# Embedding gathers tracked and throttled in pairs, and the order of two Vector-engine steps around the second block of the interaction stage

A Trainium2 kernel in raw Bass, reviewed for correctness before it was run.

## The reference

~~~python
import numpy as np
import jax
import jax.numpy as jnp
def _softmax(x, axis=-1):
    return jax.nn.softmax(x, axis=axis)
def _gelu(x):
    return jax.nn.gelu(x, approximate=True)
def _silu(x):
    return jax.nn.silu(x)
def _sigmoid(x):
    return jax.nn.sigmoid(x)
def _layernorm(x, axis=-1, eps=1e-05):
    m = jnp.mean(x, axis=axis, keepdims=True)
    v = jnp.var(x, axis=axis, keepdims=True)
    return (x - m) / jnp.sqrt(v + eps)
def _scatter_add(tgt, idx, src, axis=0):
    return tgt.at[idx].add(src)
def _segment_sum(src, seg, n):
    return jax.ops.segment_sum(src, seg, n)
kernel_name = 'mk_dlrm_tower_d1_rec_r8_e07e4a'
def setup_inputs(seed: int=0):
    np.random.seed(seed)
    _w = jnp.asarray
    def _rec_inputs():
        import jax
        import jax.numpy as jnp
        _tk = jax.random.key(seed)
        dense_ctx = jax.random.normal(jax.random.fold_in(_tk, 190), (512, 16), jnp.float32)
        ids = jnp.stack([jax.random.randint(jax.random.fold_in(_tk, 200 + f), (512,), 0, v, jnp.int32) for f, v in enumerate([1250, 12500, 1250, 1250, 1000, 1000, 1000, 12500, 12500, 125000, 1000, 1250, 12500, 12500, 1000, 1250, 12500, 1250, 1000, 1250, 12500, 12500, 1000, 1000, 1000, 1250, 1250])], axis=1)
        tbl_0 = 0.05 * jax.random.normal(jax.random.fold_in(_tk, 500 + 0), (1250, 128), jnp.float32)
        tbl_1 = 0.05 * jax.random.normal(jax.random.fold_in(_tk, 500 + 1), (12500, 128), jnp.float32)
        tbl_2 = 0.05 * jax.random.normal(jax.random.fold_in(_tk, 500 + 2), (1250, 128), jnp.float32)
        tbl_3 = 0.05 * jax.random.normal(jax.random.fold_in(_tk, 500 + 3), (1250, 128), jnp.float32)
        tbl_4 = 0.05 * jax.random.normal(jax.random.fold_in(_tk, 500 + 4), (1000, 128), jnp.float32)
        tbl_5 = 0.05 * jax.random.normal(jax.random.fold_in(_tk, 500 + 5), (1000, 128), jnp.float32)
        tbl_6 = 0.05 * jax.random.normal(jax.random.fold_in(_tk, 500 + 6), (1000, 128), jnp.float32)
        tbl_7 = 0.05 * jax.random.normal(jax.random.fold_in(_tk, 500 + 7), (12500, 128), jnp.float32)
        tbl_8 = 0.05 * jax.random.normal(jax.random.fold_in(_tk, 500 + 8), (12500, 128), jnp.float32)
        tbl_9 = 0.05 * jax.random.normal(jax.random.fold_in(_tk, 500 + 9), (125000, 128), jnp.float32)
        tbl_10 = 0.05 * jax.random.normal(jax.random.fold_in(_tk, 500 + 10), (1000, 128), jnp.float32)
        tbl_11 = 0.05 * jax.random.normal(jax.random.fold_in(_tk, 500 + 11), (1250, 128), jnp.float32)
        tbl_12 = 0.05 * jax.random.normal(jax.random.fold_in(_tk, 500 + 12), (12500, 128), jnp.float32)
        tbl_13 = 0.05 * jax.random.normal(jax.random.fold_in(_tk, 500 + 13), (12500, 128), jnp.float32)
        tbl_14 = 0.05 * jax.random.normal(jax.random.fold_in(_tk, 500 + 14), (1000, 128), jnp.float32)
        tbl_15 = 0.05 * jax.random.normal(jax.random.fold_in(_tk, 500 + 15), (1250, 128), jnp.float32)
        tbl_16 = 0.05 * jax.random.normal(jax.random.fold_in(_tk, 500 + 16), (12500, 128), jnp.float32)
        tbl_17 = 0.05 * jax.random.normal(jax.random.fold_in(_tk, 500 + 17), (1250, 128), jnp.float32)
        tbl_18 = 0.05 * jax.random.normal(jax.random.fold_in(_tk, 500 + 18), (1000, 128), jnp.float32)
        tbl_19 = 0.05 * jax.random.normal(jax.random.fold_in(_tk, 500 + 19), (1250, 128), jnp.float32)
        tbl_20 = 0.05 * jax.random.normal(jax.random.fold_in(_tk, 500 + 20), (12500, 128), jnp.float32)
        tbl_21 = 0.05 * jax.random.normal(jax.random.fold_in(_tk, 500 + 21), (12500, 128), jnp.float32)
        tbl_22 = 0.05 * jax.random.normal(jax.random.fold_in(_tk, 500 + 22), (1000, 128), jnp.float32)
        tbl_23 = 0.05 * jax.random.normal(jax.random.fold_in(_tk, 500 + 23), (1000, 128), jnp.float32)
        tbl_24 = 0.05 * jax.random.normal(jax.random.fold_in(_tk, 500 + 24), (1000, 128), jnp.float32)
        tbl_25 = 0.05 * jax.random.normal(jax.random.fold_in(_tk, 500 + 25), (1250, 128), jnp.float32)
        tbl_26 = 0.05 * jax.random.normal(jax.random.fold_in(_tk, 500 + 26), (1250, 128), jnp.float32)
        _rk = jax.random.fold_in(_tk, 7)
        W_top1 = 0.0521996 * jax.random.normal(jax.random.fold_in(_tk, 801), (367, 512), jnp.float32)
        W_top2 = 0.0441942 * jax.random.normal(jax.random.fold_in(_tk, 802), (512, 256), jnp.float32)
        W_top3 = 0.0625 * jax.random.normal(jax.random.fold_in(_tk, 803), (256, 1), jnp.float32)
        b_top1 = jnp.zeros((512,), jnp.float32)
        b_top2 = jnp.zeros((256,), jnp.float32)
        return (dense_ctx, ids, tbl_0, tbl_1, tbl_2, tbl_3, tbl_4, tbl_5, tbl_6, tbl_7, tbl_8, tbl_9, tbl_10, tbl_11, tbl_12, tbl_13, tbl_14, tbl_15, tbl_16, tbl_17, tbl_18, tbl_19, tbl_20, tbl_21, tbl_22, tbl_23, tbl_24, tbl_25, tbl_26, W_top1, b_top1, W_top2, b_top2, W_top3)
    dense_ctx, ids, tbl_0, tbl_1, tbl_2, tbl_3, tbl_4, tbl_5, tbl_6, tbl_7, tbl_8, tbl_9, tbl_10, tbl_11, tbl_12, tbl_13, tbl_14, tbl_15, tbl_16, tbl_17, tbl_18, tbl_19, tbl_20, tbl_21, tbl_22, tbl_23, tbl_24, tbl_25, tbl_26, W_top1, b_top1, W_top2, b_top2, W_top3 = _rec_inputs()
    def _L0_rec_setup():
        import jax, jax.numpy as jnp
        import numpy as np
        key = jax.random.key(seed)
        B, F, D = (2048, 27, 128)
        inputs = jax.random.normal(key, (B, F, D), dtype=jnp.float32)
        return {'inputs': inputs, 'num_feas': F}
    _L0_rec_all = _L0_rec_setup()
    _L0_rec_in = {k: v for k, v in _L0_rec_all.items() if k in ()}
    del _L0_rec_all
    return {'dense_ctx': dense_ctx, 'ids': ids, 'tbl_0': tbl_0, 'tbl_1': tbl_1, 'tbl_2': tbl_2, 'tbl_3': tbl_3, 'tbl_4': tbl_4, 'tbl_5': tbl_5, 'tbl_6': tbl_6, 'tbl_7': tbl_7, 'tbl_8': tbl_8, 'tbl_9': tbl_9, 'tbl_10': tbl_10, 'tbl_11': tbl_11, 'tbl_12': tbl_12, 'tbl_13': tbl_13, 'tbl_14': tbl_14, 'tbl_15': tbl_15, 'tbl_16': tbl_16, 'tbl_17': tbl_17, 'tbl_18': tbl_18, 'tbl_19': tbl_19, 'tbl_20': tbl_20, 'tbl_21': tbl_21, 'tbl_22': tbl_22, 'tbl_23': tbl_23, 'tbl_24': tbl_24, 'tbl_25': tbl_25, 'tbl_26': tbl_26, 'W_top1': W_top1, 'b_top1': b_top1, 'W_top2': W_top2, 'b_top2': b_top2, 'W_top3': W_top3}
def reference(dense_ctx, ids, tbl_0, tbl_1, tbl_2, tbl_3, tbl_4, tbl_5, tbl_6, tbl_7, tbl_8, tbl_9, tbl_10, tbl_11, tbl_12, tbl_13, tbl_14, tbl_15, tbl_16, tbl_17, tbl_18, tbl_19, tbl_20, tbl_21, tbl_22, tbl_23, tbl_24, tbl_25, tbl_26, W_top1, b_top1, W_top2, b_top2, W_top3):
    import jax
    import jax.numpy as jnp
    def _L0_rec_ref(inputs, num_feas):
        import jax, jax.numpy as jnp
        import numpy as np
        dot_products = jnp.einsum('bnd,bmd->bnm', inputs, inputs)
        r, c = np.tril_indices(num_feas, k=-1)
        flat_interactions = dot_products[:, c, r]
        return flat_interactions
    e = jnp.stack([tbl_0[ids[:, 0]], tbl_1[ids[:, 1]], tbl_2[ids[:, 2]], tbl_3[ids[:, 3]], tbl_4[ids[:, 4]], tbl_5[ids[:, 5]], tbl_6[ids[:, 6]], tbl_7[ids[:, 7]], tbl_8[ids[:, 8]], tbl_9[ids[:, 9]], tbl_10[ids[:, 10]], tbl_11[ids[:, 11]], tbl_12[ids[:, 12]], tbl_13[ids[:, 13]], tbl_14[ids[:, 14]], tbl_15[ids[:, 15]], tbl_16[ids[:, 16]], tbl_17[ids[:, 17]], tbl_18[ids[:, 18]], tbl_19[ids[:, 19]], tbl_20[ids[:, 20]], tbl_21[ids[:, 21]], tbl_22[ids[:, 22]], tbl_23[ids[:, 23]], tbl_24[ids[:, 24]], tbl_25[ids[:, 25]], tbl_26[ids[:, 26]]], axis=1)
    z = _L0_rec_ref(e, 27)
    z = z.reshape(z.shape[0], -1)
    h = jnp.concatenate([z, dense_ctx], axis=1)
    h = jnp.maximum(h @ W_top1 + b_top1, 0.0)
    h = jnp.maximum(h @ W_top2 + b_top2, 0.0)
    y = h @ W_top3
    return y
_drawn_inputs = setup_inputs
def setup_inputs(seed=0):
    import zlib
    import numpy as np
    out = dict(_drawn_inputs(seed))
    spreads = {'b_top1': (0.0, 0.1), 'b_top2': (0.0, 0.1)}
    factors = {}
    for name, (base, spread) in spreads.items():
        noise = np.random.default_rng([zlib.crc32(name.encode()), seed]).standard_normal(out[name].shape)
        drawn = base * np.exp(spread * noise) if base else spread * noise
        out[name] = jnp.asarray(drawn.astype(out[name].dtype))
    for name, factor in factors.items():
        out[name] = (out[name] * factor).astype(out[name].dtype)
    return out
~~~

## The kernel before

This version passed the check below.

~~~python
import numpy as np
import concourse.bass as bass
from concourse import mybir
from contextlib import ExitStack
B = 512
F = 27
D = 128
ND = 16
H1, H2 = 512, 256
P = 128
T = B // P
SLOT = 32
GS = P // SLOT
GROUPS = P // GS
UNIT = 8
GB = 3
HS = 2
HM = HS * SLOT
HN = HS * F
UNITS = GROUPS // UNIT
BANK = 512
HALF = (F - 1) // 2
MERGED = HALF + 1
TURNED = HALF * SLOT
ROWS = HALF * F + HALF
KC = 3
KL = ROWS - (KC - 1) * P
assert 0 < KL and KL + ND <= P
CR = 125
CA = CR // 16 * 16
ROWS_OH = {4: 1000, 5: 1000, 6: 1000, 0: 1250, 10: 1000, 14: 1000, 18: 1000, 2: 1250, 22: 1000, 23: 1000, 24: 1000}
ONEHOT = list(ROWS_OH)
X = len(ONEHOT)
CHS = [r // CR for r in ROWS_OH.values()]
CHM = max(CHS)
KINDS = sorted(set(CHS))
ACT_CS = [1 if ch == KINDS[0] else 2 for ch in CHS]
DVE_CS = [ch - a for ch, a in zip(CHS, ACT_CS)]
NT = 4
GATHERED = [f for f in range(F) if f not in ONEHOT]
NG = len(GATHERED)
ORDER = ONEHOT + GATHERED
TRANS = 4
TG = [(a, min(a + TRANS, NG)) for a in range(0, NG, TRANS)]
NTG = len(TG)
EB = 3
MC = H1 // P
MC2 = H2 // P
WARM = 11
TURN_BUSY = 2
BETWEEN = [0, 1, 1, 0, 1, 1, 1, 1, 1, 1, 1]
EARLY_TR = sum(BETWEEN)
assert len(BETWEEN) == X
def fill_order():
    groups = [("tr", t, g) for t in range(T) for g in range(NTG)]
    order = []
    for n in range(X):
        order.append(("oh", n))
        order += groups[:BETWEEN[n]]
        groups = groups[BETWEEN[n]:]
    return order + groups
def tower(nc, ids, ids_t, dense_t, tbls, w1, w2, cols, pick, y):
    fp32, i32 = mybir.dt.float32, mybir.dt.int32
    ALU = mybir.AluOpType
    ACT = mybir.ActivationFunctionType
    FILLS = fill_order()
    FILL_NO = {w: i for i, w in enumerate(FILLS)}
    EARLY = FILLS[:X + EARLY_TR]
    def bank(i):
        return i % 4 if i < len(EARLY) else i % 2
    def before(i):
        return next((j for j in range(i - 1, -1, -1) if bank(j) == bank(i)), None)
    def taker(i):
        return "act" if i < len(EARLY) or i % 2 else "dve"
    def taken_of(i):
        return sum(taker(j) == taker(i) for j in range(i + 1))
    with ExitStack() as ctx:
        def sb(name, shape, dt=fp32):
            return ctx.enter_context(nc.sbuf_tensor(name, shape, dt))
        def pb(name, shape):
            return ctx.enter_context(nc.psum_tensor(name, shape, fp32))
        def sem(name):
            return ctx.enter_context(nc.semaphore(name))
        ids_sb = sb("ids_sb", [P, T, F], i32)
        ids_bc = sb("ids_bc", [P, NT, B], i32)
        table = sb("table", [CR, NT, CHM * D])
        onehot = sb("onehot", [CR, 2, CHM, B])
        row_int = sb("row_int", [P, len(KINDS), CHM], i32)
        row_nos = sb("row_nos", [P, len(KINDS), CHM])
        emb = sb("emb", [P, EB, NG, D])
        embT = sb("embT", [P, T, P, SLOT])
        ident = sb("ident", [P, P])
        prod = sb("prod", [P, 2, GROUPS, MERGED])
        pairs = sb("pairs", [P, 2, TURNED])
        pairsT = sb("pairsT", [P, T, KC, P])
        pick_sb = sb("pick_sb", [P, 3, MERGED], i32)
        w1_sb = sb("w1_sb", [P, KC, H1])
        w2_sb = sb("w2_sb", [P, MC, H2])
        cols_sb = sb("cols_sb", [P, MC + 2 * MC2])
        b1_sb = cols_sb[:, 0:MC]
        b2_sb = cols_sb[:, MC:MC + MC2]
        w3_sb = cols_sb[:, MC + MC2:MC + 2 * MC2]
        h1 = sb("h1", [P, MC, P])
        h2 = sb("h2", [P, MC2, P])
        y_sb = sb("y_sb", [1, B])
        fill = pb("fill", [P, 4, BANK])
        gram = [pb(f"gram{i}", [P, BANK]) for i in range(GB)]
        gram = [g[:, 0:UNIT * HN].rearrange("p (g j) -> p g j", j=HN) for g in gram]
        layer = [fill[:, 2 + i, :] for i in range(2)]
        sums3 = pb("sums3", [1, P])[:]
        ids_in = sem("ids_in")
        idsbc_in = [sem(f"idsbc_in{n}") for n in range(X)]
        table_in = [sem(f"table_in{n}") for n in range(X)]
        w_in = sem("w_in")
        gathered = [[sem(f"gathered{t}_{g}") for g in range(NTG)] for t in range(T)]
        row_made = sem("row_made")
        row_ready = sem("row_ready")
        ident_zero = sem("ident_zero")
        ident_ready = sem("ident_ready")
        zeros_ready = sem("zeros_ready")
        onehot_v = sem("onehot_v")
        distance_ready = sem("distance_ready")
        onehot_a = sem("onehot_a")
        filled = sem("filled")
        taken_v = sem("taken_v")
        taken_a = sem("taken_a")
        gram_ready = sem("gram_ready")
        prod_a = sem("prod_a")
        merged = sem("merged")
        columns_ready = sem("columns_ready")
        pairs_ready = sem("pairs_ready")
        turned = sem("turned")
        pairsT_a = sem("pairsT_a")
        pairsT_v = sem("pairsT_v")
        layer1_ready = sem("layer1_ready")
        h1_a = sem("h1_a")
        h1_v = sem("h1_v")
        layer2_ready = sem("layer2_ready")
        h2_a = sem("h2_a")
        h2_v = sem("h2_v")
        layer3_ready = sem("layer3_ready")
        y_ready = sem("y_ready")
        y_out = sem("y_out")
        block = ctx.enter_context(nc.Block())
        @block.sync
        def _(sp):
            def load_onehot(n):
                f = ONEHOT[n]
                if n >= NT:
                    sp.wait_ge(filled, FILL_NO[("oh", n - NT)] + 1)
                sp.dma_start(ids_bc[:, n % NT, :], ids_t[f:f + 1, :].broadcast_to([P, B])).then_inc(idsbc_in[n], 16)
                rows = tbls[f].rearrange("(p c) d -> p (c d)", c=CHS[n])
                size = CHS[n] * D
                sp.dma_start(table[0:CA, n % NT, 0:size], rows[0:CA]).then_inc(table_in[n], 16)
                sp.dma_start(table[CA:CR, n % NT, 0:size], rows[CA:CR]).then_inc(table_in[n], 16)
            sp.dma_start(ids_sb[:], ids.rearrange("(t p) f -> p t f", p=P)).then_inc(ids_in, 16)
            for n in range(NT):
                load_onehot(n)
            sp.dma_start(w1_sb[:], w1).then_inc(w_in, 16)
            sp.dma_start(w2_sb[:], w2.rearrange("(c p) n -> p c n", p=P)).then_inc(w_in, 16)
            sp.dma_start(cols_sb[:], cols).then_inc(w_in, 16)
            sp.dma_start(pick_sb[:], pick).then_inc(w_in, 16)
            sp.dma_start(pairsT[KL:KL + ND, :, KC - 1, :], dense_t.rearrange("n (t b) -> n t b", t=T)).then_inc(w_in, 16)
            for n in range(NT, X):
                load_onehot(n)
            sp.wait_ge(y_ready, T)
            sp.dma_start(y, y_sb[:, :]).then_inc(y_out, 16)
            sp.wait_ge(y_out, 16)
        @block.gpsimd
        def _(pool):
            for k, ch in enumerate(KINDS):
                nc.gpsimd.iota(row_int[:, k, :], pattern=[[1, CHM]], base=0, channel_multiplier=ch).then_inc(row_made, 1)
            nc.gpsimd.memset(ident[:], 0.0).then_inc(ident_zero, 1)
            pool.wait_ge(ident_zero, 1)
            nc.gpsimd.affine_select(out=ident[:], in_=ident[:], compare_op=ALU.not_equal, fill=1.0, base=0,
                                    pattern=[[-1, P]], channel_multiplier=1).then_inc(ident_ready, 1)
            pool.wait_ge(ids_in, 16)
            for t in range(T):
                for g, (a, e) in enumerate(TG):
                    if t >= EB:
                        pool.wait_ge(filled, FILL_NO[("tr", t - EB, g)] + 1)
                    for n in range(a, e):
                        f = GATHERED[n]
                        nc.gpsimd.indirect_dma_start(
                            out=emb[:, t % EB, n, :], out_offset=None, in_=tbls[f],
                            in_offset=bass.IndirectOffsetOnAxis(ap=ids_sb[:, t, f:f + 1], axis=0),
                        ).then_inc(gathered[t][g], 16)
        def row_no(n, c):
            k = KINDS.index(CHS[n])
            return row_nos[0:CR, k, c:c + 1]
        def take_fill(eng, copy, taken, what):
            i = FILL_NO[what]
            eng.wait_ge(filled, i + 1)
            if what[0] == "oh":
                copy(embT[:, :, :, what[1]].rearrange("p t b -> p (t b)"), fill[:, bank(i), :]).then_inc(taken, 1)
            else:
                _, t, g = what
                a, e = TG[g]
                copy(embT[:, t, :, X + a:X + e],
                     fill[:, bank(i), 0:(e - a) * P].rearrange("p (n b) -> p b n", b=P)).then_inc(taken, 1)
        @block.vector
        def _(dve):
            def make_onehot(n):
                if n >= 2:
                    dve.wait_ge(filled, FILL_NO[("oh", n - 2)] + 1)
                dve.wait_ge(idsbc_in[n], 16)
                for c in range(DVE_CS[n]):
                    nc.vector.tensor_scalar(onehot[:, n % 2, c, :], ids_bc[0:CR, n % NT, :], row_no(n, c),
                                            None, ALU.is_equal).then_inc(onehot_v, 1)
            def take_transposes(*groups):
                for t, g in groups:
                    if taker(FILL_NO[("tr", t, g)]) == "dve":
                        take_fill(dve, nc.vector.tensor_copy, taken_v, ("tr", t, g))
            def take_products(t, u):
                i = t * UNITS + u
                dve.wait_ge(prod_a, i + 1)
                for k, col in enumerate((HALF, F, F + HALF)):
                    if k > 0:
                        dve.wait_ge(merged, 3 * i + k)
                    nc.vector.copy_predicated(prod[:, t % 2, u * UNIT:(u + 1) * UNIT, :],
                                              pick_sb[:, k, :].unsqueeze(1).broadcast_to([P, UNIT, MERGED]),
                                              gram[i % GB][:, :, col:col + MERGED]).then_inc(merged, 1)
            def turn(t):
                dve.wait_ge(merged, 3 * UNITS * (t + 1))
                if t >= 2:
                    dve.wait_ge(turned, t - 1)
                by_column = prod[:, t % 2, :, :].rearrange("p g c -> p c g")
                nc.vector.transpose(pairs[:, t % 2, :].rearrange("p (i c) -> p c i", c=HALF),
                                    by_column[:, 0:HALF, :]).then_inc(columns_ready, 1)
                dve.wait_ge(columns_ready, t + 1)
                nc.vector.transpose(pairs[:, t % 2, HALF * F:HALF * F + SLOT],
                                    by_column[:, HALF, :]).then_inc(pairs_ready, 1)
            def take_turned(t):
                dve.wait_ge(turned, t + 1)
                nc.vector.tensor_copy(pairsT[0:KL, t, KC - 1, :], layer[1][0:KL, 0:P]).then_inc(pairsT_v, 1)
            def take_layer1(t):
                dve.wait_ge(layer1_ready, 2 * t + 2)
                if t > 0:
                    dve.wait_ge(layer2_ready, 2 * t)
                for m in (2, 3):
                    nc.vector.tensor_scalar(h1[:, m, :], layer[1][:, (m - 2) * P:(m - 1) * P], b1_sb[:, m:m + 1],
                                            0.0, ALU.add, ALU.max).then_inc(h1_v, 1)
            def take_layer2(t):
                dve.wait_ge(layer2_ready, 2 * t + 2)
                if t > 0:
                    dve.wait_ge(layer3_ready, t)
                nc.vector.tensor_scalar(h2[:, 1, :], layer[1][:, 0:P], b2_sb[:, 1:2], 0.0, ALU.add,
                                        ALU.max).then_inc(h2_v, 1)
            def take_layer3(t):
                dve.wait_ge(layer3_ready, t + 1)
                nc.vector.tensor_copy(y_sb[:, t * P:(t + 1) * P].rearrange("o (g s) -> o s g", s=GS),
                                      sums3.rearrange("o (s g) -> o s g", s=GS)).then_inc(y_ready, 1)
            nc.vector.memset(embT[:, :, :, F:SLOT].rearrange("p t b s -> p (t b) s"), 0.0).then_inc(zeros_ready, 1)
            dve.wait_ge(row_made, len(KINDS))
            nc.vector.tensor_copy(row_nos[:], row_int[:]).then_inc(row_ready, 1)
            dve.wait_ge(row_ready, 1)
            for n in range(X):
                make_onehot(n)
            dve.wait_ge(w_in, 80)
            dve.wait_ge(zeros_ready, 1)
            for u in range(UNITS):
                take_products(0, u)
            turn(0)
            for u in range(UNITS):
                take_products(1, u)
            turn(1)
            take_turned(0)
            take_layer1(0)
            take_transposes((2, 1))
            take_layer2(0)
            take_transposes((2, 2))
            take_turned(1)
            take_layer3(0)
            take_layer1(1)
            take_transposes((2, 3))
            take_layer2(1)
            take_layer3(1)
            for u in range(UNITS):
                take_products(2, u)
            turn(2)
            take_transposes((3, 0))
            take_turned(2)
            take_transposes((3, 1))
            take_layer1(2)
            take_transposes((3, 2))
            take_layer2(2)
            take_layer3(2)
            take_transposes((3, 3))
            for u in range(UNITS):
                take_products(3, u)
            turn(3)
            take_turned(3)
            take_layer1(3)
            take_layer2(3)
            take_layer3(3)
        @block.scalar
        def _(act):
            def take_transposes(*groups):
                for t, g in groups:
                    if taker(FILL_NO[("tr", t, g)]) == "act":
                        take_fill(act, nc.scalar.copy, taken_a, ("tr", t, g))
            def take_products(t, u):
                i = t * UNITS + u
                act.wait_ge(gram_ready, i + 1)
                if t >= 2 and u == 0:
                    act.wait_ge(pairs_ready, t - 1)
                nc.scalar.copy(prod[:, t % 2, u * UNIT:(u + 1) * UNIT, :],
                               gram[i % GB][:, :, 0:MERGED]).then_inc(prod_a, 1)
            def take_turned(t):
                act.wait_ge(turned, t + 1)
                nc.scalar.copy(pairsT[:, t, 0:2, :],
                               layer[0][:, 0:2 * P].rearrange("p (k b) -> p k b", k=2)).then_inc(pairsT_a, 1)
            def take_layer1(t):
                act.wait_ge(layer1_ready, 2 * t + 1)
                if t > 0:
                    act.wait_ge(layer2_ready, 2 * t)
                for m in (0, 1):
                    nc.scalar.activation(h1[:, m, :], layer[0][:, m * P:(m + 1) * P], ACT.Relu,
                                         bias=b1_sb[:, m:m + 1]).then_inc(h1_a, 1)
            def take_layer2(t):
                act.wait_ge(layer2_ready, 2 * t + 1)
                if t > 0:
                    act.wait_ge(layer3_ready, t)
                nc.scalar.activation(h2[:, 0, :], layer[0][:, 0:P], ACT.Relu, bias=b2_sb[:, 0:1]).then_inc(h2_a, 1)
            def onehot_chunk(n):
                if n >= 2:
                    act.wait_ge(filled, FILL_NO[("oh", n - 2)] + 1)
                act.wait_ge(idsbc_in[n], 16)
                for c in range(DVE_CS[n], CHS[n]):
                    nc.scalar.activation(onehot[:, n % 2, c, :], ids_bc[0:CR, n % NT, :], ACT.Abs, bias=row_no(n, c),
                                         scale=-1.0).then_inc(distance_ready, 1)
                for c in range(DVE_CS[n], CHS[n]):
                    act.wait_ge(distance_ready, sum(ACT_CS[:n]) + c - DVE_CS[n] + 1)
                    chunk = onehot[:, n % 2, c, :]
                    nc.scalar.activation(chunk, chunk, ACT.Relu, bias=1.0, scale=-1.0).then_inc(onehot_a, 1)
            act.wait_ge(row_ready, 1)
            onehot_chunk(0)
            onehot_chunk(1)
            act.wait_ge(zeros_ready, 1)
            for what in EARLY:
                take_fill(act, nc.scalar.copy, taken_a, what)
                if what[0] == "oh" and what[1] + 2 < X:
                    onehot_chunk(what[1] + 2)
            act.wait_ge(w_in, 80)
            act.wait_ge(zeros_ready, 1)
            for u in range(UNITS):
                take_products(0, u)
            for u in range(UNITS):
                take_products(1, u)
            take_turned(0)
            take_layer1(0)
            take_transposes((2, 1))
            take_layer2(0)
            take_transposes((2, 2))
            take_turned(1)
            take_layer1(1)
            take_transposes((2, 3))
            take_layer2(1)
            for u in range(UNITS):
                take_products(2, u)
            take_transposes((3, 0))
            take_turned(2)
            take_transposes((3, 1))
            take_layer1(2)
            take_transposes((3, 2))
            take_layer2(2)
            take_transposes((3, 3))
            for u in range(UNITS):
                take_products(3, u)
            take_turned(3)
            take_layer1(3)
            take_layer2(3)
        @block.tensor
        def _(pe):
            def bank_free(i):
                j = before(i)
                if j is not None:
                    pe.wait_ge(taken_v if taker(j) == "dve" else taken_a, taken_of(j))
            def one_hot(n):
                i = FILL_NO[("oh", n)]
                bank_free(i)
                ch = CHS[n]
                pe.wait_ge(table_in[n], 32)
                for c in range(ch):
                    if c >= DVE_CS[n]:
                        pe.wait_ge(onehot_a, sum(ACT_CS[:n]) + c - DVE_CS[n] + 1)
                    else:
                        pe.wait_ge(onehot_v, sum(DVE_CS[:n]) + c + 1)
                    last = nc.tensor.matmul(fill[:, bank(i), :], table[:, n % NT, c * D:(c + 1) * D],
                                            onehot[:, n % 2, c, :], start=(c == 0), stop=(c == ch - 1))
                last.then_inc(filled, 1)
            def transposes(t, g):
                i = FILL_NO[("tr", t, g)]
                bank_free(i)
                a, e = TG[g]
                pe.wait_ge(gathered[t][g], 16 * (e - a))
                for n in range(a, e):
                    last = nc.tensor.transpose(fill[:, bank(i), (n - a) * P:(n - a + 1) * P], emb[:, t % EB, n, :],
                                               ident[:])
                last.then_inc(filled, 1)
            def products(t, u):
                i = t * UNITS + u
                if u == 0:
                    last_fill = max(FILL_NO[("tr", t, NTG - 1)], FILL_NO[("oh", X - 1)])
                    for j in (last_fill - 1, last_fill):
                        pe.wait_ge(taken_v if taker(j) == "dve" else taken_a, taken_of(j))
                if i >= GB:
                    pe.wait_ge(merged, 3 * (i - GB + 1))
                for g in range(UNIT):
                    for h in range(GS // HS):
                        b = (u * UNIT + g) * GS + HS * h
                        pair = embT[:, t, b:b + HS, :]
                        last = nc.tensor.matmul(gram[i % GB][HM * h:HM * (h + 1), g, :],
                                                pair.rearrange("p b s -> p (b s)"), pair[:, :, 0:F],
                                                start=True, stop=True)
                last.then_inc(gram_ready, 1)
            def turn(t):
                pe.wait_ge(pairs_ready, t + 1)
                if t == 0:
                    pe.wait_ge(taken_a, len(EARLY))
                else:
                    pe.wait_ge(h2_a, t)
                    pe.wait_ge(h2_v, t)
                for k in range(KC):
                    rows = KL if k == KC - 1 else P
                    last = nc.tensor.transpose(layer[k // 2][0:rows, k % 2 * P:(k % 2 + 1) * P],
                                               pairs[:, t % 2, k * P:k * P + rows], ident[:])
                last.then_inc(turned, 1)
            def layer1(t, ms):
                pe.wait_ge(pairsT_a, t + 1)
                pe.wait_ge(pairsT_v, t + 1)
                for m in ms:
                    for k in range(KC):
                        rows = KL + ND if k == KC - 1 else P
                        last = nc.tensor.matmul(layer[m // 2][:, m % 2 * P:(m % 2 + 1) * P],
                                                w1_sb[0:rows, k, m * P:(m + 1) * P], pairsT[0:rows, t, k, :],
                                                start=(k == 0), stop=(k == KC - 1))
                last.then_inc(layer1_ready, 1)
            def layer2(t):
                for m2 in range(MC2):
                    if m2 == 1:
                        pe.wait_ge(h1_v, 2 * t + 2)
                    for m in range(MC):
                        pe.wait_ge(h1_a if m < 2 else h1_v, 2 * t + (2 if m2 == 0 and m < 2 else m % 2 + 1))
                        last = nc.tensor.matmul(layer[m2][:, 0:P], w2_sb[:, m, m2 * P:(m2 + 1) * P], h1[:, m, :],
                                                start=(m == 0), stop=(m == MC - 1))
                    last.then_inc(layer2_ready, 1)
            def layer3(t):
                pe.wait_ge(h2_v, t + 1)
                pe.wait_ge(h2_a, t + 1)
                if t > 0:
                    pe.wait_ge(y_ready, t)
                for m2 in range(MC2):
                    last = nc.tensor.matmul(sums3, w3_sb[:, m2:m2 + 1], h2[:, m2, :],
                                            start=(m2 == 0), stop=(m2 == MC2 - 1))
                last.then_inc(layer3_ready, 1)
            def keep_busy(b, count):
                for _ in range(count):
                    nc.tensor.matmul(fill[:, b, :].rearrange("p (r c) -> p r c", r=4), ident[:],
                                     ident[:].unsqueeze(1).broadcast_to([P, 4, P]), start=True, stop=True)
            pe.wait_ge(ident_ready, 1)
            keep_busy(3, WARM)
            for what in EARLY:
                if what[0] == "oh":
                    one_hot(what[1])
                else:
                    transposes(what[1], what[2])
            pe.wait_ge(zeros_ready, 1)
            for u in range(UNITS):
                products(0, u)
            for u in range(UNITS):
                products(1, u)
            pe.wait_ge(w_in, 80)
            turn(0)
            layer1(0, (0, 1))
            layer1(0, (2, 3))
            transposes(2, 1)
            layer2(0)
            transposes(2, 2)
            turn(1)
            layer3(0)
            layer1(1, (0, 1))
            layer1(1, (2, 3))
            transposes(2, 3)
            layer2(1)
            layer3(1)
            for u in range(UNITS):
                products(2, u)
            transposes(3, 0)
            turn(2)
            transposes(3, 1)
            layer1(2, (0, 1))
            layer1(2, (2, 3))
            transposes(3, 2)
            layer2(2)
            layer3(2)
            transposes(3, 3)
            for u in range(UNITS):
                products(3, u)
            keep_busy(0, TURN_BUSY)
            turn(3)
            layer1(3, (0, 1))
            layer1(3, (2, 3))
            layer2(3)
            layer3(3)
def kernel(**inputs):
    import concourse.bacc as bacc
    from concourse.bass_utils import run_bass_kernel_spmd as run
    nc = bacc.Bacc("TRN2", target_bir_lowering=False, num_devices=1)
    arrays = {}
    def give(name, a):
        a = np.ascontiguousarray(a)
        arrays[name] = a
        return nc.dram_tensor(name, a.shape, mybir.dt.from_np(a.dtype), kind="ExternalInput").ap()
    w_top1 = np.asarray(inputs["W_top1"])
    w1 = np.zeros((KC * P, H1), w_top1.dtype)
    pick = np.zeros((GS, SLOT, 3, MERGED), np.int32)
    pick[1::HS, :, 1] = 1
    for j in range(F):
        c = j if j < HALF else j - HALF
        for i in ((j + r) % F for r in range(1, HALF + 1)):
            hi, lo = max(ORDER[i], ORDER[j]), min(ORDER[i], ORDER[j])
            w1[HALF * F + i if c == HALF else HALF * i + c] = w_top1[hi * (hi - 1) // 2 + lo]
            pick[0::HS, i, 0, c] = j >= HALF
            pick[1::HS, i, 2, c] = j >= HALF
    w1[ROWS:ROWS + ND] = w_top1[F * (F - 1) // 2:]
    w1 = w1.reshape(KC, P, H1).transpose(1, 0, 2)
    ids = give("ids_dram", inputs["ids"])
    ids_t = give("ids_t_dram", np.asarray(inputs["ids"]).T)
    dense = np.asarray(inputs["dense_ctx"]).T.reshape(ND, T, GROUPS, GS).transpose(0, 1, 3, 2)
    dense_t = give("dense_t_dram", dense.reshape(ND, B))
    tbls = [give(f"tbl_{f}_dram", inputs[f"tbl_{f}"]) for f in range(F)]
    w1 = give("w1_dram", w1)
    w2 = give("w2_dram", inputs["W_top2"])
    columns = [np.asarray(inputs[n]).reshape(-1, P) for n in ("b_top1", "b_top2", "W_top3")]
    cols = give("cols_dram", np.concatenate(columns).T)
    pick = give("pick_dram", pick.reshape(P, 3, MERGED))
    y = nc.dram_tensor("y_dram", (B, 1), mybir.dt.float32, kind="ExternalOutput").ap()
    tower(nc, ids, ids_t, dense_t, tbls, w1, w2, cols, pick, y.rearrange("b o -> o b"))
    r = run(nc, [arrays], core_ids=[0])
    return r.results[0]["y_dram"]
~~~

## The change

The change bounds how many indirect gathers the Pool queue has in flight. Each pair of gathers gets its own semaphore, and the queue waits for the pair issued two pairs earlier before it issues a new one. The transposes on TensorE wait for the pairs that make up their group instead of for one group-wide count. On VectorE, the copy of block 0's turned rows now comes before the turning of block 1, so that the first top layer can start sooner.

~~~diff
--- before.py
+++ after.py
@@ -38,8 +38,9 @@
 DVE_CS = [ch - a for ch, a in zip(CHS, ACT_CS)]
 NT = 4
 GATHERED = [f for f in range(F) if f not in ONEHOT]
 NG = len(GATHERED)
+assert NG % 2 == 0
 ORDER = ONEHOT + GATHERED
 TRANS = 4
 TG = [(a, min(a + TRANS, NG)) for a in range(0, NG, TRANS)]
 NTG = len(TG)
@@ -111,9 +112,9 @@
         ids_in = sem("ids_in")
         idsbc_in = [sem(f"idsbc_in{n}") for n in range(X)]
         table_in = [sem(f"table_in{n}") for n in range(X)]
         w_in = sem("w_in")
-        gathered = [[sem(f"gathered{t}_{g}") for g in range(NTG)] for t in range(T)]
+        gathered = [[sem(f"gathered{t}_{k}") for k in range(NG // 2)] for t in range(T)]
         row_made = sem("row_made")
         row_ready = sem("row_ready")
         ident_zero = sem("ident_zero")
         ident_ready = sem("ident_ready")
@@ -179,13 +180,16 @@
                 for g, (a, e) in enumerate(TG):
                     if t >= EB:
                         pool.wait_ge(filled, FILL_NO[("tr", t - EB, g)] + 1)
                     for n in range(a, e):
+                        if n % 2 == 0 and t * NG + n >= 4:
+                            before = (t * NG + n) // 2 - 2
+                            pool.wait_ge(gathered[before // (NG // 2)][before % (NG // 2)], 32)
                         f = GATHERED[n]
                         nc.gpsimd.indirect_dma_start(
                             out=emb[:, t % EB, n, :], out_offset=None, in_=tbls[f],
                             in_offset=bass.IndirectOffsetOnAxis(ap=ids_sb[:, t, f:f + 1], axis=0),
-                        ).then_inc(gathered[t][g], 16)
+                        ).then_inc(gathered[t][n // 2], 16)
         def row_no(n, c):
             k = KINDS.index(CHS[n])
             return row_nos[0:CR, k, c:c + 1]
         def take_fill(eng, copy, taken, what):
@@ -262,10 +266,10 @@
                 take_products(0, u)
             turn(0)
             for u in range(UNITS):
                 take_products(1, u)
+            take_turned(0)
             turn(1)
-            take_turned(0)
             take_layer1(0)
             take_transposes((2, 1))
             take_layer2(0)
             take_transposes((2, 2))
@@ -392,9 +396,10 @@
             def transposes(t, g):
                 i = FILL_NO[("tr", t, g)]
                 bank_free(i)
                 a, e = TG[g]
-                pe.wait_ge(gathered[t][g], 16 * (e - a))
+                for k in range(a // 2, e // 2):
+                    pe.wait_ge(gathered[t][k], 32)
                 for n in range(a, e):
                     last = nc.tensor.transpose(fill[:, bank(i), (n - a) * P:(n - a + 1) * P], emb[:, t % EB, n, :],
                                                ident[:])
                 last.then_inc(filled, 1)
~~~

## The check

The check is the build for the chip, then a run in the instruction-level simulator with its race detector on. The run must end, and the outputs must be finite and agree with the reference within bounds. The ways it can end:

A. it passes
B. a data race: two accesses to the same memory (SBUF, PSUM or DRAM) that nothing orders, a PSUM bank conflict among them
C. a semaphore race: a wait that different increments can meet, or an increment or clear that is not ordered with a wait and can change what the wait sees
D. deadlock or hang: instructions wait on each other for ever, whether the build finds the cycle, the simulator stops, or the run times out
E. NaN or inf turns up in an output or on the way
F. wrong values: finite, but they differ from the reference by more than the check allows
G. a read of memory that was never written or still holds another tile's data, or an access out of bounds
H. the build refuses the kernel: no space, an operand or instruction that the hardware rules do not allow, or a check of the builder such as low-precision accumulation
I. the chip stops the program with an error

## The review, before the run

The change touches three things: the `gathered` semaphores, the new Pool waits, and the VectorE order of `take_turned(0)` and `turn(1)`.

**Counts on `gathered`.** `NG` is 27 − 11 = 16, so `TG` is (0,4), (4,8), (8,12), (12,16) and each block has eight pair semaphores. Gathers n and n+1 (n even) both go to `gathered[t][n // 2]` with 16 each, for a final total of 32. TensorE waits 32 on k in `range(a // 2, e // 2)`, which is 0–1, 2–3, 4–5, 6–7. Every group boundary is even, so no pair straddles two groups. Two DMAs share a semaphore, and the Trainium skill's "DMA: Bandwidth & Descriptors" warns that only the full count shows both have landed. Both waiters ask for 32, the full count, so no partial sum can meet a wait.

**Pool throttle indices.** `before = (t * NG + n) // 2 - 2` starts at 0 (t=0, n=4) and ends at 29 (t=3, n=14), which is `gathered[3][5]`. The awaited pair was always issued earlier on the same queue, and its DMAs wait for nothing later. The throttle alone cannot lock up.

**Name shadowing.** `before` is also the function that `bank_free` uses. The assignment sits inside the Pool body, so it is local there. That body never calls the function, and the TensorE closure still sees the one in `tower`.

**Reuse of `emb`.** Only t=3 reuses a slot (`t % EB` = 0). `pool.wait_ge(filled, FILL_NO[("tr", t - EB, g)] + 1)` still precedes those gathers. `filled` rises after the transposes of block 0, group g, which themselves waited for both pairs. So the old write, the read and the new write stay ordered. These block 0 transposes are in `EARLY` and need nothing from block 3.

**VectorE swap, deadlock.** `take_turned(0)` needs `turned` ≥ 1. TensorE reaches `turn(0)` after `products(1, 3)`, where i=7 needs `merged` ≥ 15. VectorE has issued all 24 merges by then, and `turn(0)` there has already given `pairs_ready` = 1. `taken_a` and `w_in` do not depend on the swapped steps. TensorE then waits for `pairsT_a` and `pairsT_v`, which ScalarE and VectorE now both supply without `turn(1)`. TensorE's `turn(1)` comes after `layer2(0)` and waits `pairs_ready` ≥ 2, while VectorE runs `turn(1)` before `take_layer1(0)`. No cycle appears.

**VectorE swap, lost ordering.** `pairsT_v` ≥ 1 formerly implied that `turn(1)` had finished, so this place deserves the least trust.
- `pairs[:, 1]` is read by TensorE's `turn(1)` behind `pairs_ready` ≥ 2 and rewritten by VectorE's `turn(3)` behind `turned` ≥ 2.
- `prod[:, 1]` is rewritten by ScalarE at t=3 behind `act.wait_ge(pairs_ready, t - 1)`, which is 2.
- `turn(1)` still waits `merged` ≥ 24 for its own reads, and `columns_ready` ≥ 2 between its two transposes.

No reader leaned on the old implication.

**PSUM banks.** TensorE's `turn(0)` writes `fill` banks 2 and 3. ScalarE then reads bank 2 and VectorE reads bank 3. `layer1(0)` overwrites them only after both pairsT waits. The gram banks keep their `merged` guards.

**Uninitialised reads.** `pairsT[0:108]` of the last chunk comes from the copy and rows 108–123 from the dense load, waited through `w_in` 80. Both are unchanged.

**Build limits.** The semaphores rise from 68 to 84, against the 256 on the core that the Trainium skill's overview gives, of which some are reserved. No SBUF or PSUM shape changes. `assert NG % 2 == 0` holds for 16.

**Numerics.** The same operations run on the same data.

Chances: A 95%, B 1%, C 1%, D 1%, E 0.3%, F 0.5%, G 0.2%, H 0.7%, I 0.3%.

Forecast: A

## The result

The version passed the check. It also gave the right result on a Trainium2 chip.

## An earlier try

An earlier version of this change failed with a semaphore race:

~~~text
SemaphoreRace: Pool (I-122) waits for semaphore $124 gathered0_0 >= 16, which can be met by Pool (I-113) (incremented it to 16) and also by Pool (I-119) (incremented it to 48): on hardware the wait may pass after either.
~~~

From that version to this one:

~~~diff
--- before.py
+++ after.py
@@ -39,12 +39,12 @@
 NT = 4
 GATHERED = [f for f in range(F) if f not in ONEHOT]
 NG = len(GATHERED)
+assert NG % 2 == 0
 ORDER = ONEHOT + GATHERED
 TRANS = 4
 TG = [(a, min(a + TRANS, NG)) for a in range(0, NG, TRANS)]
 NTG = len(TG)
 EB = 3
-AHEAD = 3
 MC = H1 // P
 MC2 = H2 // P
 WARM = 11
@@ -113,7 +113,7 @@
         idsbc_in = [sem(f"idsbc_in{n}") for n in range(X)]
         table_in = [sem(f"table_in{n}") for n in range(X)]
         w_in = sem("w_in")
-        gathered = [[sem(f"gathered{t}_{g}") for g in range(NTG)] for t in range(T)]
+        gathered = [[sem(f"gathered{t}_{k}") for k in range(NG // 2)] for t in range(T)]
         row_made = sem("row_made")
         row_ready = sem("row_ready")
         ident_zero = sem("ident_zero")
@@ -181,14 +181,14 @@
                     if t >= EB:
                         pool.wait_ge(filled, FILL_NO[("tr", t - EB, g)] + 1)
                     for n in range(a, e):
-                        if n >= AHEAD:
-                            ahead = (n - AHEAD) // TRANS
-                            pool.wait_ge(gathered[t][ahead], 16 * (n - AHEAD - TG[ahead][0] + 1))
+                        if n % 2 == 0 and t * NG + n >= 4:
+                            before = (t * NG + n) // 2 - 2
+                            pool.wait_ge(gathered[before // (NG // 2)][before % (NG // 2)], 32)
                         f = GATHERED[n]
                         nc.gpsimd.indirect_dma_start(
                             out=emb[:, t % EB, n, :], out_offset=None, in_=tbls[f],
                             in_offset=bass.IndirectOffsetOnAxis(ap=ids_sb[:, t, f:f + 1], axis=0),
-                        ).then_inc(gathered[t][g], 16)
+                        ).then_inc(gathered[t][n // 2], 16)
         def row_no(n, c):
             k = KINDS.index(CHS[n])
             return row_nos[0:CR, k, c:c + 1]
@@ -267,8 +267,8 @@
             turn(0)
             for u in range(UNITS):
                 take_products(1, u)
+            take_turned(0)
             turn(1)
-            take_turned(0)
             take_layer1(0)
             take_transposes((2, 1))
             take_layer2(0)
@@ -397,7 +397,8 @@
                 i = FILL_NO[("tr", t, g)]
                 bank_free(i)
                 a, e = TG[g]
-                pe.wait_ge(gathered[t][g], 16 * (e - a))
+                for k in range(a // 2, e // 2):
+                    pe.wait_ge(gathered[t][k], 32)
                 for n in range(a, e):
                     last = nc.tensor.transpose(fill[:, bank(i), (n - a) * P:(n - a + 1) * P], emb[:, t % EB, n, :],
                                                ident[:])
~~~

## Which parts matter

Each of these was run through the same check:

- the change without its part at lines 115 to 115 (from `gathered = [[sem(f"gathered{t}_{g}") for g in range(NTG)] for t in ran`) of the kernel before: was refused by the build ("IndexError: list index out of range /   line 544, in kernel: tower(nc, ids, ids_t, dense_t, tbls, w1, w2, cols, pick, y.rearrange("b o -> o b")) /   line 170, in tower: @block.gpsimd")
- the change without its part at lines 187 to 187 (from `).then_inc(gathered[t][g], 16)`) of the kernel before: failed with a semaphore race ("SemaphoreRace: Pool (I-125) waits for semaphore $124 gathered0_0 >= 32, which can be met by Pool (I-113) (incremented it to 16), Pool (I-116) (incremented it to 32) and also by Pool (I-119) (incremented it to 48), Pool (I-122) (incremented it to 64): on hardware the wait may pass after either.")
- the change without its part at lines 396 to 396 (from `pe.wait_ge(gathered[t][g], 16 * (e - a))`) of the kernel before: deadlocked ("DeadlockException: Deadlock detected! / simulate(): machine quiescent with 15 timeline(s) still parked — deadlock: /   core 0 I-278: parked on SemWait { wait: SyncWait { sync_type: semaphore, id: 164, ant_name: Some("filled"), wait_mode: sem_ge_imm, wait_value: Some(3), wait_reg: None }, receive_overhead_ns: 8 }")

## Why

**The pair semaphores.** Gathers n and n+1, with n even, both do `.then_inc(gathered[t][n // 2], 16)`, so each semaphore ends at 32. Pool waits `pool.wait_ge(gathered[before // (NG // 2)][before % (NG // 2)], 32)` and TensorE waits `pe.wait_ge(gathered[t][k], 32)`. Both ask for the final total, so neither wait can pass until both gathers are complete.

The earlier try kept one semaphore per group of four and waited for part of its total. At t=0, n=3 its expression gives `16 * (3 - 3 - 0 + 1)`, which is 16. By then three gathers had been issued on that semaphore, and the tool refused: "can be met by Pool (I-113) (incremented it to 16) and also by Pool (I-119) (incremented it to 48)". In the run without the new `.then_inc`, the increments to 16, 32, 48 and 64 at I-113, I-116, I-119 and I-122 are the gathers n=0 to n=3 of block 0. By the same spacing, I-113 and I-119 in the earlier try are n=0 and n=2, and I-122, at the place of n=3, has the refused wait.

**The three lines belong together.** Each was left out alone.

- Without the longer list, `gathered[t]` has four entries. The index `n // 2` first reaches 4 at n=8, and the build stops with "IndexError: list index out of range".
- Without the new `.then_inc`, gathers n=0 to n=3 again share `gathered[0][0]`. The wait for 32 at n=4 can then be met by either half of the four. The tool reports that race at I-125.
- Without the new TensorE wait, `16 * (e - a)` asks for 64. The message counts 15 parked timelines and names one, which waits for `filled` to reach 3.

In that last run the code order is as follows. Pool issues gathers n=0 and n=1 first, and they are the only increments of `gathered[0][0]`, which stops at 32. TensorE reaches `transposes(0, 0)`, waits there for 64, and only after that would do `last.then_inc(filled, 1)`. That increment would bring `filled` to 3, since `FILL_NO[("tr", 0, 0)]` is 2. So TensorE waits for an increment that no instruction makes, and the waiter for `filled` waits for TensorE. ScalarE's `take_fill` for that group and Pool's first gather of t=3 both need this value. The message does not say which of them I-278 is.

**The throttle.** `before = (t * NG + n) // 2 - 2` always names a pair issued earlier on the same queue. Dropping the `- 2` would make Pool wait for the pair it is about to issue, and it would hang (not run).

**Reuse of `emb`.** Only t=3 writes a used slot. `pool.wait_ge(filled, FILL_NO[("tr", t - EB, g)] + 1)` holds it until TensorE has read block 0's group. This line is unchanged.

**The VectorE order.** `take_turned(0)` waits for `turned`, which TensorE raises after `products(1, 3)`. There i=7, and `pe.wait_ge(merged, 3 * (i - GB + 1))` needs 15. VectorE has already issued 24 merges. Had the call moved above the block 1 `take_products` loop, `merged` would stand at 12. VectorE would then wait for TensorE's later `turn(0)` while TensorE waited for merge 15, a deadlock (not run). With `turn(1)` now later, TensorE's read of its output is still held by `pe.wait_ge(pairs_ready, t + 1)`, and ScalarE's rewrite of its input `prod` by `act.wait_ge(pairs_ready, t - 1)`.

**What is not settled.** No run takes out the VectorE swap or the Pool wait alone. The whole change passes with the swap, and the kernel before passed without it, so the swap is not shown to be needed. Nothing shown measures whether the throttle or the swap saves time.

## On a chip

This version also gave the right result on a Trainium2 chip, so what stays open includes timing and repeatability, about which nothing is shown. The Trainium skill's "Debugging Trainium Hangs" lists too many descriptors on the Pool queue as a cause of hangs. Nothing shown says whether the simulator models that limit, or how near the kernel came to it with or without the throttle.

## The review in hindsight

The forecast was right. The deciding step was in the first paragraph of checks: "Both waiters ask for 32, the full count, so no partial sum can meet a wait." That is the property the earlier try lacked and that the run without the new `.then_inc` lost again. The review also checked that no pair straddles two groups, which the TensorE wait loop needs.

The deadlock argument for the swap was worked with the right numbers: `merged` at 15 for i=7, against 24 merges already issued.

The review named the lost ordering after the VectorE swap as the place of least trust, and no run tests that place alone. Every failure shown concerns `gathered`: its list length, its increment index or the values waited for. The review went through those counts and closed them, so the forecast did not suffer.

## What to carry to other kernels

When several DMAs in flight add to one semaphore, check that each wait asks for the total of everything that may have been issued on it before that wait passes, later DMAs that nothing holds back included; a smaller value can be met by a different set of completions. To wait at a finer grain, give each unit its own semaphore. Then change the list, the index in every `.then_inc` and every waiter's index and value together: the runs here show a build error, a semaphore race and a deadlock when one of the three is left behind.
